# A change to a kernel

A Trainium2 kernel in Tile for eight cores. Each change is traced through the code before it is run; then its result is given, and at the end why.

## The inputs

From the reference program:

~~~python
kernel_name = 'mk_prb_d1_jaxref_r8_989fe9'
_drawn_inputs = setup_float32
def setup_float32(seed: int=0):
    np.random.seed(seed)
    _w = jnp.asarray
    def _L0_attn_setup():
        import jax, jax.numpy as jnp
        import numpy as np
        H = 16
        TOPK_RATIO = 0.05
        LN_EPS = 1e-05
        def _layernorm(t, gamma, beta):
            mu = t.mean(-1, keepdims=True)
            var = t.var(-1, keepdims=True)
            return (t - mu) * jax.lax.rsqrt(var + LN_EPS) * gamma + beta
        key = jax.random.key(0)
        ks = jax.random.split(key, 4)
        B, N, C = (2, 256, 128)
        x = jax.random.normal(ks[0], (B, N, C), dtype=jnp.float32)
        Wqkv = jax.random.normal(ks[1], (3 * C, C), dtype=jnp.float32) * (1.0 / np.sqrt(C))
        Wproj = jax.random.normal(ks[2], (C, C), dtype=jnp.float32) * (1.0 / np.sqrt(C))
        return {'x': x, 'Wqkv': Wqkv, 'bqkv': jnp.zeros((3 * C,), jnp.float32), 'q_gamma': jnp.ones((C // H,), jnp.float32), 'q_beta': jnp.zeros((C // H,), jnp.float32), 'k_gamma': jnp.ones((C // H,), jnp.float32), 'k_beta': jnp.zeros((C // H,), jnp.float32), 'alpha': jnp.full((H,), 0.5, jnp.float32), 'Wproj': Wproj, 'bproj': jnp.zeros((C,), jnp.float32)}
    _L0_attn_in = _L0_attn_setup()
    def _L0_ffn_setup():
        import jax, jax.numpy as jnp
        import numpy as np
        NUM_OPS, B, T, D = (8, 8, 64, 128)
        key = jax.random.key(0)
        k1, k2, k3, k4 = jax.random.split(key, 4)
        x = jax.random.normal(k1, (B, T, D), dtype=jnp.float32)
        W = jax.random.normal(k2, (NUM_OPS, D, D), dtype=jnp.float32) * 0.02
        b = jnp.zeros((NUM_OPS, D), dtype=jnp.float32)
        logits = 0.001 * jax.random.normal(k3, (NUM_OPS,), dtype=jnp.float32)
        u = jax.random.uniform(k4, (NUM_OPS,), dtype=jnp.float32, minval=1e-06, maxval=1.0 - 1e-06)
        return {'x': x, 'W': W, 'b': b, 'logits': logits, 'u': u}
    _L0_ffn_in = _L0_ffn_setup()
    _d = {'L0_attn_x': _L0_attn_in['x'], 'L0_attn_Wqkv': _L0_attn_in['Wqkv'], 'L0_attn_bqkv': _L0_attn_in['bqkv'], 'L0_attn_q_gamma': _L0_attn_in['q_gamma'], 'L0_attn_q_beta': _L0_attn_in['q_beta'], 'L0_attn_k_gamma': _L0_attn_in['k_gamma'], 'L0_attn_k_beta': _L0_attn_in['k_beta'], 'L0_attn_alpha': _L0_attn_in['alpha'], 'L0_attn_Wproj': _L0_attn_in['Wproj'], 'L0_attn_bproj': _L0_attn_in['bproj'], 'L0_ffn_W': _L0_ffn_in['W'], 'L0_ffn_b': _L0_ffn_in['b'], 'L0_ffn_logits': _L0_ffn_in['logits'], 'L0_ffn_u': _L0_ffn_in['u']}
    _x0 = _d['L0_attn_x']
    _d['L0_attn_x'] = jax.random.normal(jax.random.fold_in(jax.random.key(0), 1), (32, 256, 128), dtype=_x0.dtype)
    del _x0
    return _d
def setup_float32(seed=0):
    import zlib
    import numpy as np
    out = dict(_drawn_inputs(seed))
    spreads = {'L0_attn_bqkv': (0.0, 0.1),
     'L0_attn_q_gamma': (1.0, 0.2),
     'L0_attn_q_beta': (0.0, 0.1),
     'L0_attn_k_gamma': (1.0, 0.2),
     'L0_attn_k_beta': (0.0, 0.8),
     'L0_attn_alpha': (0.5, 0.6),
     'L0_attn_bproj': (0.0, 0.1),
     'L0_ffn_b': (0.0, 0.1)}
    factors = {}
    for name, (base, spread) in spreads.items():
        noise = np.random.default_rng([zlib.crc32(name.encode()), seed]).standard_normal(out[name].shape)
        drawn = base * np.exp(spread * noise) if base else spread * noise
        out[name] = jnp.asarray(drawn.astype(out[name].dtype))
    for name, factor in factors.items():
        out[name] = (out[name] * factor).astype(out[name].dtype)
    return out
def setup_inputs():
    return {k: jnp.asarray(v).astype(jnp.bfloat16) for k, v in setup_float32(0).items()}
~~~

## The kernel

This version passes the check below. Parts that the changes do not touch are left out, as marked.

~~~python
import numpy as np
import ml_dtypes
import concourse.bass as bass
from concourse import mybir
F32, F16, BF16, F32R, U16 = mybir.dt.float32, mybir.dt.float16, mybir.dt.bfloat16, mybir.dt.float32r, mybir.dt.uint16
ALU = mybir.AluOpType
AF = mybir.ActivationFunctionType
AX = mybir.AxisListType
NB = 4
SCALE = 1.0 / float(np.sqrt(8.0))
EPS = 1e-5
def input_shard_spec():
    return {"L0_attn_x": (("core_a", "core_b", "hbm"), None, None)}
def kernel(tc, ins, outs):
    nc = tc.nc
    V, A, G, T, S = nc.vector, nc.scalar, nc.gpsimd, nc.tensor, nc.sync
    x, out = ins["L0_attn_x"], outs[0]
    blk = (np.arange(128)[:, None] // 8 == np.arange(128)[None, :] // 8).astype(np.float32)
    eye = np.eye(128, dtype=np.float32)
    sel = np.zeros((128, 4, 128), np.float32)
    for g in range(4):
        for j in range(4):
# ... lines 23 to 33 left out
    with (
# ... lines 35 to 38 left out
        tc.tile_pool(name="dram", bufs=1, space=bass.MemoryType.DRAM) as dp,
    ):
        xts = [cp.tile([128, 2, 128], BF16, name=f"xt{b}") for b in range(NB)]
        S.dma_start(out=xts[0][:], in_=x[0].rearrange("(p t) c -> p t c", t=2))
        wq = cp.tile([128, 3, 128], BF16, name="wq")
        A.dma_start(out=wq[:], in_=ins["L0_attn_Wqkv"].rearrange("(s o) c -> o s c", s=3))
        k16 = cp.tile([128, 3, 128], F16, name="k16")
# ... lines 46 to 48 left out
        rw = cp.tile([1, 640], BF16, name="rw")
# ... lines 50 to 55 left out
        def row(nm, lo=0, n=None):
            a, m = off[nm]
            return rw[0:1, a + lo:a + lo + (m if n is None else n)]
        def load_row(eng, nm):
            eng.dma_start(out=row(nm), in_=ins[nm][:].unsqueeze(0))
        load_row(S, "L0_attn_bqkv")
        bavg = cp.tile([128, 128], F32R, name="bavg")
        for nm in ("L0_attn_k_gamma", "L0_attn_k_beta", "L0_attn_q_gamma", "L0_attn_q_beta"):
            load_row(S, nm)
        ksel = cp.tile([128, 2, 4, 128], F16, name="ksel")
# ... lines 66 to 68 left out
        wp_ = cp.tile([128, 128], BF16, name="wp_")
        S.dma_start(out=wp_[:], in_=ins["L0_attn_Wproj"][:, :])
        kexp = cp.tile([64, 512], F16, name="kexp")
# ... lines 72 to 75 left out
        fb = cp.tile([2, 128], BF16, name="fb")
        S.dma_start(out=fb[0:1], in_=ins["L0_attn_bproj"][:].unsqueeze(0))
        epst = cp.tile([128, 1], F32, name="epst")
        V.memset(epst[:], EPS)
        onec = cp.tile([128, 1], F32, name="onec")
        V.memset(onec[:], 1.0)
        e8 = cp.tile([128, 1], BF16, name="e8")
        V.memset(e8[:], 1e-8)
        ones = cp.tile([1, 256], BF16, name="ones")
        V.memset(ones[:], 1.0)
        ones2 = cp.tile([2, 128], BF16, name="ones2")
        V.memset(ones2[:], 1.0)
        KP = cp.tile([128, 4, 256], F16, name="KP")
        QP = [cp.tile([128, 4, 256], F16, name=f"QP{b}") for b in range(2)]
        QTM = [cp.tile([128, 2, 4, 4, 32], F16, name=f"QTM{b}") for b in range(2)]
        VP = [cp.tile([128, 2, 16, 9], BF16, name=f"VP{b}") for b in range(NB)]
        KE = [[cp.tile([128, 4, 256], F16, name=f"KE{b}{g}") for g in range(4)] for b in range(2)]
        KT = [[cp.tile([128, 4, 256], F16, name=f"KT{b}{g}") for g in range(4)] for b in range(2)]
        KD = [[cp.tile([128, 4, 128], F16, name=f"KD{b}{g}") for g in range(4)] for b in range(2)]
        KN = cp.tile([128, 4, 128], F16, name="KN")
        B8 = [cp.tile([128, 2, 4, 9], F32, name=f"B8{b}") for b in range(3)]
        for t_ in B8:
            V.memset(t_[:], 3.0e38)
        idr = cp.tile([128, 2, 128], F32R, name="idr")
        def zero(t_):
            G.memset(t_[:].rearrange("p j n -> p (j n)").bitcast(F32), 0.0)
        def zero_set(b):
            G.memset(QTM[b][:], 0.0)
            for k in (1, 2, 3) if b else (0,):
                G.memset(VP[k][:], 1.0)
            if b:
                zero(QP[b])
            for ts_ in (KD, KE, KT):
                for t_ in ts_[b]:
                    zero(t_)
                yield
        def set_rows(b, keys):
            for g in range(4):
                t_, (lo, n, i) = keys[b][g], (13, 1, 5) if keys is KE else (8, 5, 0)
                S.dma_start(out=t_[32 * g + lo:32 * g + lo + n], in_=ck16[i:i + n, :].rearrange("r (j n) -> r j n", j=4))
        for _ in zero_set(0):
# ... lines 117 to 119 left out
        wqk = cp.tile([128, 256], F16, name="wqk")
        bqk = cp.tile([128, 2], BF16, name="bqk")
        bqc = cp.tile([128, 2], F32, name="bqc")
        bqr = cp.tile([1, 256], F16, name="bqr")
        wv = cp.tile([128, 128], BF16, name="wv")
        gb = cp.tile([128, 4], F32, name="gb")
        pw = pp.tile([128, 512], F32, name="pw", tag="st", bufs=4)
        pc = pp.tile([128, 16], F32, name="pc", tag="st", bufs=4)
        rx = cp.tile([1, 4, 16, 8], BF16, name="rx")
        def first_consts():
            T.matmul(pw[:, 0:128], lhsT=wq[:, 0, :], rhs=cmat, start=True, stop=True)
            T.matmul(pw[:, 128:256], lhsT=wq[:, 1, :], rhs=cmat, start=True, stop=True)
            T.matmul(pw[:, 256:384], lhsT=wq[:, 2, :], rhs=ident, start=True, stop=True)
            for i in range(2):
                T.matmul(pc[:, i:i + 1], lhsT=row("L0_attn_bqkv", 128 * i, 128), rhs=ones[0:1, 0:1], start=True, stop=True)
            A.copy(out=wqk[:], in_=pw[:, 0:256])
            A.copy(out=bqk[:], in_=pc[:, 0:2])
        def more_consts():
            T.matmul(pc[:, 8:10], lhsT=cmat, rhs=bqk[:], start=True, stop=True)
            A.copy(out=bqc[:], in_=pc[:, 8:10])
            A.activation(bavg[:], bmask, AF.Copy, scale=0.125)
            V.tensor_copy(rx[:], row("L0_attn_q_gamma", 0, 32).rearrange("p (i d) -> p i d", i=4).unsqueeze(2).to_broadcast([1, 4, 16, 8]))
        def gain_consts():
            for i in range(4):
                T.matmul(pc[:, 2 + i:3 + i], lhsT=rx[0:1, i].rearrange("p a d -> p (a d)"), rhs=ones[0:1, 0:1], start=True, stop=True)
            V.tensor_copy(gb[:], pc[:, 2:6])
        def more_consts2():
            for i, c in enumerate((1.0, -1.0)):
                A.activation(idr[:, i, :], ident, AF.Copy, scale=c)
            A.copy(out=wv[:], in_=pw[:, 256:384])
            pb = pp.tile([1, 256], F32, name="pb", tag="sc", bufs=3)
            for i in range(2):
                T.matmul(pb[:, 128 * i:128 * i + 128], lhsT=bqk[:, i:i + 1], rhs=cmat, start=True, stop=True)
            A.copy(out=bqr[:], in_=pb[:])
        late = {}
        def late_consts():
            pw2 = pp.tile([128, 512], F32, name="ms", tag="st", bufs=4)
            T.matmul(pw2[:, 0:128], lhsT=wp_[:], rhs=ident, start=True, stop=True)
            wpt = cp.tile([128, 128], F32, name="wpt")
            A.copy(out=wpt[:], in_=pw2[:, 0:128])
            al = cp.tile([128, 6], F32, name="al")
            ax = cp.tile([1, 16, 8], BF16, name="ax")
            G.tensor_copy(ax[:], row("L0_attn_alpha").unsqueeze(2).to_broadcast([1, 16, 8]))
            yield 3
            pa = pp.tile([128, 32], F32, name="pa", tag="st", bufs=4)
            T.matmul(pa[:, 0:1], lhsT=ax[:].rearrange("p a d -> p (a d)"), rhs=ones[0:1, 0:1], start=True, stop=True)
            T.matmul(pa[:, 8:16], lhsT=ones[:, 0:128], rhs=row("L0_ffn_logits"), start=True, stop=True)
            T.matmul(pa[:, 16:24], lhsT=ones[:, 0:128], rhs=row("L0_ffn_u"), start=True, stop=True)
            lu = cp.tile([128, 2, 8], F32, name="lu")
            A.copy(out=lu[:].rearrange("p a b -> p (a b)"), in_=pa[:, 8:24])
            alb = cp.tile([128, 1], F32, name="alb")
            A.copy(out=alb[:], in_=pa[:, 0:1])
            yield 2
            A.activation(al[:, 0:1], alb[:], AF.Abs)
            A.activation(al[:, 2:3], alb[:], AF.Sign)
            A.activation(al[:, 1:2], al[:, 0:1], AF.Exp, scale=-1.0)
            lnu = cp.tile([128, 8], F32, name="lnu")
            A.activation(lnu[:], lu[:, 1, :], AF.Ln)
            yield 2
            lm = cp.tile([128, 8], F32, name="lm")
            V.max(out=lm[:], in_=lu[:, 0, :])
            yield 2
            A.activation(al[:, 3:4], al[:, 1:2], AF.Ln, bias=onec[:])
            A.activation(al[:, 3:4], al[:, 3:4], AF.Exp, scale=-1.0)
            el = cp.tile([128, 8], F32, name="el")
            A.activation(el[:], lu[:, 0, :], AF.Exp, bias=lm[:, 0:1], scale=-1.0)
            yield 2
            G.tensor_scalar(al[:, 3:4], al[:, 3:4], -0.5, al[:, 2:3], op0=ALU.add, op1=ALU.mult)
            G.tensor_scalar(al[:, 4:5], al[:, 3:4], 1.0, 0.5, op0=ALU.mult, op1=ALU.add)
            G.tensor_scalar(al[:, 5:6], al[:, 3:4], -1.0, 0.5, op0=ALU.mult, op1=ALU.add)
            for i, nm in ((4, "wpa"), (5, "wpn")):
                late[nm] = cp.tile([128, 128], BF16, name=nm)
                G.tensor_scalar(late[nm][:], wpt[:], al[:, i:i + 1], 1.0, op0=ALU.mult, op1=ALU.mult)
            sc = cp.tile([128, 8], F32, name="sc")
            G.tensor_tensor(sc[:], el[:], lnu[:], op=ALU.mult)
            yield 6
            sm = cp.tile([128, 8], F32, name="sm")
            V.max(out=sm[:], in_=sc[:])
            si = cp.tile([128, 8], mybir.dt.uint32, name="si")
            V.max_index(out=si[:], in_max=sm[:], in_values=sc[:])
            yield
            idx = S.value_load(si[0:1, 0:1], min_val=0, max_val=7)
            wf = cp.tile([128, 128], BF16, name="wf")
            S.dma_start(out=wf[:], in_=ins["L0_ffn_W"][bass.ds(idx, 1)].rearrange("o d e -> d (o e)"))
            S.dma_start(out=fb[1:2], in_=ins["L0_ffn_b"][bass.ds(idx, 1), :])
            late.update(wf=wf)
        st = {}
        every = [cp.tile([128, 8, 256], BF16, name=f"every{b}") for b in range(NB)]
        def fill_keys(b, dst):
            for g in range(4):
                st[b]["fill"](dst[b % 2][g], g, 0, 256, 512)
        def moments(b):
            mv = st.setdefault(b, {})["mv"] = cp.tile([128, 2, 2], F32, name=f"mv{b}")
            bs = bp.tile([128, 2, 6], F32, name="bs")
            for t in range(2):
                V.bn_stats(out=bs[:, t, :], in_=xts[b][:, t, :])
            for t in range(2):
                V.bn_aggr(out=mv[:, t, :], in_=bs[:, t, :])
        def prologue(b):
# ... lines 219 to 221 left out
            W = 1 if E0 else 2
# ... lines 223 to 228 left out
            rs = bp.tile([128, 2], F32, name="rs")
# ... lines 230 to 232 left out
            xn = bp.tile([128, 2, 128], F16, name="xn")
            for t in range(2):
                (V if E0 else G).tensor_scalar(xn[:, t, :], xt[:, t, :], mv[:, t, 0:1], rs[:, t:t + 1], op0=ALU.subtract, op1=ALU.mult)
            yield W if b < 2 else 3
            pt = pp.tile([128, 2, 128], F16, name="pt", tag="st", bufs=4)
            xnT = s["xnT"] = bp.tile([128, 256], F16, name="xnT", bufs=4)
            for t in range(2):
                T.transpose(pt[:, t, :], xn[:, t, :], ident)
            A.copy(out=xnT[:], in_=pt[:])
            yield W
            q3 = bp.tile([128, 640], F16, name="q3")
            qk = q3[:, 0:512].rearrange("p (i n) -> p i n", i=2)
            def affine(eng, i):
                eng.tensor_scalar(qk[:, i, :], qn[:, i, :], gb[:, i:i + 1], gb[:, 2 + i:3 + i], op0=ALU.mult, op1=ALU.add)
            if E0:
                pqs, sqs, pvs, rqs, qns = {}, {}, {}, {}, {}
                for i in (1, 0):
                    pqs[i] = pp.tile([128, 256], F32, name="pq", tag="st", bufs=4)
                    T.matmul(pqs[i][:], lhsT=wqk[:, 128 * i:128 * i + 128], rhs=xnT[:], start=True, stop=True)
                for i in (1, 0):
                    sqs[i] = bp.tile([128, 256], F32R, name=f"sq{i}", bufs=1)
                    A.activation(sqs[i][:], pqs[i][:], AF.Square, bias=bqc[:, i:i + 1])
                yield W
                for i in (1, 0):
                    pvs[i] = pp.tile([128, 256], F32, name="pv", tag="sc", bufs=3)
                    T.matmul(pvs[i][:], lhsT=bavg[:], rhs=sqs[i][:], start=True, stop=True)
                for i in (1, 0):
                    rqs[i] = bp.tile([128, 256], F32, name=f"rq{i}", bufs=1)
                    A.activation(rqs[i][:], pvs[i][:], AF.Ln, bias=epst[:])
                    A.activation(rqs[i][:], rqs[i][:], AF.Exp, scale=-0.5)
                yield W
                for i in (1, 0):
                    qns[i] = bp.tile([128, 256], F32, name=f"qn{i}", bufs=1)
                    V.scalar_tensor_tensor(qns[i][:], pqs[i][:], bqc[:, i:i + 1], rqs[i][:], op0=ALU.add, op1=ALU.mult)
                    V.tensor_scalar(qk[:, i, :], qns[i][:], gb[:, i:i + 1], gb[:, 2 + i:3 + i], op0=ALU.mult, op1=ALU.add)
                yield W
            else:
                pq = pp.tile([128, 2, 256], F32, name="pq", tag="st", bufs=4)
                sq = bp.tile([128, 2, 256], F32R, name="sq", bufs=1)
                rq = bp.tile([128, 2, 256], F32, name="rq", bufs=1)
                qn = bp.tile([128, 2, 256], F32, name="qn", bufs=1)
                qc = bp.tile([128, 2, 256], F32, name="qc", bufs=1)
                for i in (1, 0):
                    T.matmul(pq[:, i, :], lhsT=wqk[:, 128 * i:128 * i + 128], rhs=xnT[:], start=True, stop=False)
                    T.matmul(pq[:, i, :], lhsT=bqr[:, 128 * i:128 * i + 128], rhs=ones[:], start=False, stop=True)
                A.activation(sq[:], pq[:], AF.Square)
                A.copy(out=qc[:], in_=pq[:])
                yield W
                pv = pp.tile([128, 2, 256], F32, name="pv", tag="st", bufs=4)
                for i in (1, 0):
                    T.matmul(pv[:, i, :], lhsT=bavg[:], rhs=sq[:, i, :], start=True, stop=True)
                A.activation(rq[:], pv[:], AF.Ln, bias=epst[:])
                A.activation(rq[:], rq[:], AF.Exp, scale=-0.5)
                yield W
# ... lines 287 to 291 left out
                    yield 1
                yield W - 1
            def pad_out(i, j0, n, eng=A):
                pz = pp.tile([128, 2, 256], F32, name="pz", tag="st", bufs=4)
                for k in range(n):
                    T.matmul(pz[:, k, :], lhsT=ksel[:, 1 - i, j0 + k, :], rhs=qk[:, i, :], start=True, stop=True)
                dst = (KP if i else QP[0])[:, j0:j0 + n, :]
                if i:
                    A.copy(out=dst, in_=pz[:, 0:n, :])
                elif eng is V:
                    V.tensor_copy(dst, pz[:, 0:n, :])
                else:
                    A.copy(out=dst, in_=pz[:, 0:n, :])
            def negate(eng, j0, n):
                eng.tensor_scalar(KN[:, j0:j0 + n, :], KP[:, j0:j0 + n, 0:128], -1.0, 1.0, op0=ALU.mult, op1=ALU.mult)
            def spread(first):
                if first:
                    for g in range(4):
                        lo = 32 * g
                        S.dma_start(out=KD[0][g][lo:lo + 8], in_=KP[lo:lo + 8, :, 128:256])
                        S.dma_start(out=KD[0][g][lo + 16:lo + 24], in_=KN[lo:lo + 8])
                for g in range(4):
                    lo = 32 * g
                    S.dma_start(out=(KE if first else KT)[0][g][lo:lo + 8], in_=KP[lo:lo + 8])
# ... lines 316 to 332 left out
            else:
                D = dp.tile([128, 640], F16, name=f"D{b}")
                S.dma_start(out=D[:], in_=q3[:])
                def fill(dst, g, lo, c0, c1):
                    S.dma_start(out=dst[32 * g + lo:32 * g + lo + 8],
                                in_=D[32 * g:32 * g + 32, c0:c1].rearrange("(j d) n -> d j n", j=4))
# ... lines 339 to 351 left out
                else:
                    yield 5 if b == 2 else 2
            yield W1
            ptk = pp.tile([128, 2, 2, 128], F16, name="ptk", tag="st", bufs=4)
            for t in range(2):
                for i in range(2):
                    T.transpose(ptk[:, t, i, :], qk[:, i, 128 * t:128 * t + 128], ident)
            qtm = QTM[b % 2]
            tks = bp.tile([128, 2, 2, 128], F16, name="tks")
            A.copy(out=tks[:], in_=ptk[:])
            yield W3
            for t in range(2):
                G.tensor_copy(qtm[:, t, :, :, 0:8].rearrange("p j g d -> p g j d"),
                              tks[:, t, 0, :].rearrange("p (g j d) -> p g j d", g=4, j=4))
            mx = bp.tile([128, 64], F16, name="mx")
            V.tensor_reduce(mx[:], tks[:].rearrange("p t i (h d) -> p (t i h) d", d=8), axis=AX.X, op=ALU.max)
            yield W1
            pmx = pp.tile([64, 128], F16, name="pmx", tag="st", bufs=4)
            T.transpose(pmx[:], mx[:], ident)
            mxT = bp.tile([64, 128], F16, name="mxT")
            A.copy(out=mxT[:], in_=pmx[:])
            pvv = pp.tile([128, 2, 128], F32, name="pvv", tag="st", bufs=4)
            for t in range(2):
                T.matmul(pvv[:, t, :], lhsT=xnT[:, 128 * t:128 * t + 128], rhs=wv[:], start=True, stop=False)
                T.matmul(pvv[:, t, :], lhsT=ones[:, 0:128], rhs=row("L0_attn_bqkv", 256, 128), start=False, stop=True)
            vp = VP[b]
            s["vp"] = True
            A.copy(out=vp[:, :, :, 0:8], in_=pvv[:].rearrange("p t (h d) -> p t h d", d=8))
            yield 2
            pls = pp.tile([128, 2, 2, 128], F32, name="pls", tag="st", bufs=4)
            for t in range(2):
                T.matmul(pls[:, t].rearrange("p i c -> p (i c)"), lhsT=mxT[:], rhs=kexp[:, 256 * t:256 * t + 256], start=True, stop=False, skip_group_check=True)
                for i in range(2):
                    T.matmul(pls[:, t, i, :], lhsT=qk[:, i, 128 * t:128 * t + 128], rhs=ident, start=False, stop=True, skip_group_check=True)
            ex = bp.tile([128, 2, 2, 128], F16, name="ex")
            A.activation(ex[:], pls[:], AF.Exp)
            yield 2
            sk = bp.tile([128, 2, 16], F32, name="sk")
            h4 = bp.tile([128, 2, 16, 4], F32, name="h4", bufs=1)
            h2 = bp.tile([128, 2, 16, 2], F32, name="h2", bufs=1)
            exk = ex[:, :, 1, :].rearrange("p t (h d) -> p t h d", d=8)
            G.tensor_tensor(h4[:], exk[:, :, :, 0:4], exk[:, :, :, 4:8], op=ALU.add)
            G.tensor_tensor(h2[:], h4[:, :, :, 0:2], h4[:, :, :, 2:4], op=ALU.add)
            G.tensor_tensor(sk[:], h2[:, :, :, 0], h2[:, :, :, 1], op=ALU.add)
            pe = pp.tile([128, 2, 128], F16, name="pe", tag="st", bufs=4)
            for t in range(2):
                T.transpose(pe[:, t, :], ex[:, t, 0, :], ident)
            eqT = bp.tile([128, 256], F16, name="eqT")
            A.copy(out=eqT[:], in_=pe[:])
            yield W3
            A.activation(sk[:], sk[:], AF.Ln)
            A.activation(sk[:], sk[:], AF.Exp, scale=-1.0)
            yield W1
            kf = bp.tile([128, 2, 16, 8], F16, name="kf")
            for t in range(2):
                G.tensor_tensor(kf[:, t], ex[:, t, 1, :].rearrange("p (h d) -> p h d", d=8),
                                sk[:, t, :].unsqueeze(2).to_broadcast([128, 16, 8]), op=ALU.mult)
            yield W3
            pkv = pp.tile([128, 144], F32, name="pkv", tag="st", bufs=4)
            for t in range(2):
                T.matmul(pkv[:], lhsT=kf[:, t].rearrange("p h d -> p (h d)"), rhs=vp[:, t].rearrange("p h d -> p (h d)"), start=(t == 0), stop=(t == 1))
            kvs = bp.tile([128, 16, 9], F32, name="kvs")
            A.copy(out=kvs[:].rearrange("p h d -> p (h d)"), in_=pkv[:])
            yield W1
            kvb = bp.tile([128, 128], BF16, name="kvb")
            ks = bp.tile([128, 1], F32, name="ks")
            ksb = bp.tile([128, 128], F16, name="ksb")
            G.tensor_scalar(ks[:], kvs[:, 0, 8:9], 1.0, 1e-6, op0=ALU.mult, op1=ALU.add)
            G.tensor_tensor(kvb[:].rearrange("p (h d) -> p h d", d=8), kvs[:, :, 0:8], bmask.rearrange("p (h d) -> p h d", d=8), op=ALU.mult)
            G.tensor_scalar(ksb[:], bmask, ks[:], 1.0, op0=ALU.mult, op1=ALU.mult)
            yield W3
            pl = pp.tile([128, 2, 256], F32, name="pl", tag="st", bufs=4)
            T.matmul(pl[:, 0, :], lhsT=kvb[:], rhs=eqT[:], start=True, stop=True)
            T.matmul(pl[:, 1, :], lhsT=ksb[:], rhs=eqT[:], start=True, stop=True)
            rl = bp.tile([128, 256], F32, name="rl", bufs=1)
            A.activation(rl[:], pl[:, 1, :], AF.Ln)
            A.activation(rl[:], rl[:], AF.Exp, scale=-1.0)
            pls = bp.tile([128, 256], F32, name="pls", bufs=1)
            A.copy(out=pls[:], in_=pl[:, 0, :])
            yield 2
            ol = s["ol"] = bp.tile([128, 256], BF16, name="ol", bufs=3)
            G.tensor_tensor(ol[:], pls[:], rl[:], op=ALU.mult)
        U = {}
        NU = 4 * NB
        NH = 4 * NU
        def pairs(n):
            u, g = divmod(n, 4)
            if u == NU - 1:
                return [(g // 2, g % 2 * 2 + k) for k in range(2)]
            return [(0, g), (1, g)]
        def diff(n, cnt=2):
            if n < 8 and cnt == 2:
                diff(n, 1)
                diff(n + 1, 1)
                return
            pd = pp.tile([128, 2, 2, 128], F32, name="dd", tag="st", bufs=4)
            for k in range(cnt):
                u = (n + k) // 4
                b, j = divmod(u, 4)
                for h, (t, g) in enumerate(pairs(n + k)):
                    q, lo = QP[b % 2][:, j, 128 * t:128 * t + 128], 32 * g
                    if cnt == 1:
                        T.matmul(pd[:, k, h, :], lhsT=q[lo:lo + 8], rhs=KP[lo:lo + 8, j, 128:256], start=True, stop=False, skip_group_check=True)
                        T.matmul(pd[:, k, h, :], lhsT=q[lo:lo + 8], rhs=KN[lo:lo + 8, j, :], start=False, stop=True, skip_group_check=True)
                    else:
                        T.matmul(pd[:, k, h, :], lhsT=q, rhs=KD[b % 2][g][:, j, :], start=True, stop=True, skip_group_check=True)
            r = wp.tile([128, cnt, 2, 128], F32R, name=f"r{cnt}", bufs=4)
            A.activation(r[:], pd[:, 0:cnt], AF.Relu)
            for k in range(cnt):
                U["r", n + k] = r[:, k]
        def scores(n):
            u, g = divmod(n, 4)
            b, j = divmod(u, 4)
            if g == 0:
                U[u] = dict(m8=wp.tile([128, 2, 4, 16], F32, name="m8"), es={})
            ps = U[u]["ps", g] = pp.tile([128, 2, 256], F32, name="sc", tag="sc", bufs=3)
            for h, (t, g) in enumerate(pairs(n)):
                q, lo = QP[b % 2][:, j, 128 * t:128 * t + 128], 32 * g
                if u < 2:
                    T.matmul(ps[:, h, :], lhsT=q[lo:lo + 8], rhs=KP[lo:lo + 8, j, :], start=(h == 0), stop=(n < 2), skip_group_check=True)
                else:
                    T.matmul(ps[:, h, :], lhsT=q, rhs=KE[b % 2][g][:, j, :], start=(h == 0), stop=False, skip_group_check=True)
            r = U.pop(("r", n), None)
            for i in range(2 if r is not None else 0):
                T.matmul(ps[:, :, 128 * i:128 * i + 128], lhsT=idr[:, i, :], rhs=r, start=False, stop=True, skip_group_check=True)
        def topk(n, other=()):
# ... lines 478 to 482 left out
            s2 = wp.tile([128, 2, w], F32, name=f"s2{w}", bufs=2 if full else 4)
# ... lines 484 to 501 left out
        def stats(u, t0=0, t1=2):
# ... lines 503 to 506 left out
            mn = wp.tile([128, n, 2, 7], F32, name="mn")
# ... lines 508 to 513 left out
            vw = wp.tile([128, t1 - t0, 4, 2], F32, name="vw")
# ... lines 515 to 520 left out
        def stats_t(u, t0=0, t1=2):
            b, j = divmod(u, 4)
            qtm = QTM[b % 2]
            n = t1 - t0
            pqa = pp.tile([128, n, 128], F16, name="pqa", tag="st", bufs=4)
            for t in range(t0, t1):
                T.transpose(pqa[:, t - t0, :], qtm[:, t, j].rearrange("p g r -> p (g r)"), ident)
            qa = U[u]["qa", t0] = wp.tile([128, 128 * n], F16, name=f"qa{n}", bufs=3 if n == 2 else 2)
            A.copy(out=qa[:], in_=pqa[:].rearrange("p t n -> p (t n)"))
        def keys_by_queries(n, dst, keys):
            u, g = divmod(n, 4)
            b, j = divmod(u, 4)
            for h, (t, g) in enumerate(pairs(n)):
                kp = keys[b % 2][g][:, j, :]
                if u == NU - 1:
                    for mh in range(2):
                        T.matmul(dst[:, h, 128 * mh:128 * mh + 128], lhsT=kp[:, 128 * mh:128 * mh + 128], rhs=U[u]["qa", t][:], start=True, stop=True)
                else:
                    T.matmul(dst[:, h, :], lhsT=kp[:, 128 * h:128 * h + 128], rhs=U[u]["qa", 0][:], start=True, stop=True)
        def wexp(n):
            u, g = divmod(n, 4)
            pE = pp.tile([128, 2, 256], F32, name="st", tag="st", bufs=4)
            keys_by_queries(n, pE, KE)
            e = wp.tile([128, 2, 256], F16, name="e", bufs=16)
            A.activation(e[:], pE[:], AF.Exp, scale=SCALE)
            U[u]["es"][g] = [e]
        def wsel_(n, on_dve, tag="st"):
            u, g = divmod(n, 4)
            pT = pp.tile([128, 2, 256], F32, name=tag, tag=tag, bufs=4 if tag == "st" else 3)
            keys_by_queries(n, pT, KT)
            em = wp.tile([128, 2, 256], F16, name="em", bufs=12)
            e = U[u]["es"][g][0]
            if on_dve:
                V.scalar_tensor_tensor(em[:], pT[:], 0.0, e[:], op0=ALU.is_ge, op1=ALU.mult)
            else:
                sg = wp.tile([128, 2, 256], U16, name="sg", bufs=6)
                A.activation(sg[:], pT[:], AF.Sign)
                G.tensor_tensor(em[:].bitcast(U16), e[:].bitcast(U16), sg[:], op=ALU.mult)
            U[u]["es"][g].append(em)
        def av_mm(n, passes=(0, 1)):
# ... lines 561 to 563 left out
            if "av" not in st[b]:
                st[b]["av"] = pp.tile([128, 2, 16, 9], F32, name="av", tag="av", bufs=1)
                st[b]["first"] = True
            av, es = st[b]["av"], U[u]["es"][g]
            for k in passes:
                for h, (t, gg) in enumerate(pairs(n)):
                    head = 4 * gg + j
                    for mh in range(2):
# ... lines 572 to 574 left out
                            lhsT, tt = es[k][:, mh, 128 * h:128 * h + 128], h
                        if n >= NH - 2:
                            if "last" not in st[b]:
                                st[b]["last"] = pp.tile([128, 4, 9], F32, name="avl", tag="st", bufs=4)
                                st[b]["first"] = True
                            at = st[b]["last"][:, gg, :]
                        else:
                            at = av[:, tt, head, :]
                        dst, rhs = (at, VP[b][:, mh, head, :]) if k else (at[:, 8:9], e8[:])
                        T.matmul(dst, lhsT=lhsT, rhs=rhs, start=st[b].pop("first", False), stop=k == 1 and mh == 1, skip_group_check=True)
        def epilogue(b, cc):
            s = st[b]
            tail = b == NB - 1
            pf = None
            def proj_pre():
                nonlocal pf
                pf = pp.tile([128, 2, 128], F32, name="pf", tag="st", bufs=4)
                for t in range(2):
                    T.matmul(pf[:, t, :], lhsT=s["xnT"][:, 128 * t:128 * t + 128], rhs=late["wf"][:], start=(t == 0), stop=False, skip_group_check=True)
                    T.matmul(pf[:, t, :], lhsT=ident, rhs=xts[b][:, t, :], start=False, stop=False, skip_group_check=True)
                    T.matmul(pf[:, t, :], lhsT=ones2[:], rhs=fb[:], start=False, stop=b >= NB - 2, skip_group_check=True)
            def linear(dst, t, start):
                T.matmul(dst, lhsT=s["ol"][:, 128 * t:128 * t + 128], rhs=late["wpn"][:], start=start, stop=False, skip_group_check=True)
            def send(fin):
                sender(b, cc, fin)
            if b >= NB - 2:
                proj_pre()
                pre = bp.tile([128, 2, 128], F32, name="pre")
# ... lines 603 to 605 left out
            rd = bp.tile([128, 2, 16], F32, name="rd", bufs=1)
            o1 = bp.tile([128, 2, 16, 8], BF16, name="o1", bufs=1)
            oT = bp.tile([128, 2, 128], BF16, name="oT")
            fin = bp.tile([128, 2, 128], BF16, name="fin")
            def recip(t0, t1):
                A.activation(rd[:, t0:t1], av[:, t0:t1, :, 8], AF.Ln)
                A.activation(rd[:, t0:t1], rd[:, t0:t1], AF.Exp, scale=-1.0)
            def turn(po, t, dst):
                T.matmul(dst, lhsT=o1[:, t].rearrange("p h d -> p (h d)"), rhs=ident, start=True, stop=True, skip_group_check=True)
            if tail:
                avj, rdj, o1j = (x_.rearrange("p t (g j) d -> p t g j d", j=4) for x_ in (av[:], rd[:].unsqueeze(3), o1[:]))
                parts = ((0, slice(0, 4)), (1, slice(0, 3)))
                for t, js in parts:
                    r_ = rdj[:, t, :, js, 0]
                    A.activation(r_, avj[:, t, :, js, 8], AF.Ln)
                    A.activation(r_, r_, AF.Exp, scale=-1.0)
                yield
                avl = s["last"]
                pfs = [pp.tile([128, 128], F32, name="pf", tag="st", bufs=4) for _ in range(2)]
                for t in range(2):
                    linear(pfs[t][:], t, True)
                yield
                for t, js in parts:
                    V.tensor_tensor(o1j[:, t, :, js], avj[:, t, :, js, 0:8], rdj[:, t, :, js].to_broadcast([128, 4, js.stop, 8]), op=ALU.mult)
                V.reciprocal(rdj[:, 1, :, 3, 0], avl[:, :, 8])
                V.tensor_tensor(o1j[:, 1, :, 3], avl[:, :, 0:8], rdj[:, 1, :, 3].to_broadcast([128, 4, 8]), op=ALU.mult)
                for t in range(2):
                    po = pp.tile([128, 128], F32, name="po", tag="st", bufs=4)
                    turn(None, t, po[:])
                    A.copy(out=oT[:, t], in_=po[:])
                for t in range(2):
                    T.matmul(pfs[t][:], lhsT=oT[:, t], rhs=late["wpa"][:], start=False, stop=True, skip_group_check=True)
                    V.tensor_tensor(fin[:, t], pfs[t][:], pre[:, t], op=ALU.add)
                send(fin)
                return
            recip(0, 2)
            an = bp.tile([128, 2, 16, 8], F32, name="an", bufs=1)
            A.copy(out=an[:], in_=av[:, :, :, 0:8])
            yield
            G.tensor_tensor(o1[:], an[:], rd[:].unsqueeze(3).to_broadcast([128, 2, 16, 8]), op=ALU.mult)
            yield
            yield
            po = pp.tile([128, 2, 128], F32, name="po", tag="st", bufs=4)
            for t in range(2):
                turn(po, t, po[:, t])
            A.copy(out=oT[:], in_=po[:])
            yield
            if b == NB - 2:
                pf = pp.tile([128, 2, 128], F32, name="pf", tag="st", bufs=4)
            else:
                proj_pre()
            for t in range(2):
                linear(pf[:, t, :], t, b == NB - 2 and t == 0)
                T.matmul(pf[:, t, :], lhsT=oT[:, t], rhs=late["wpa"][:], start=False, stop=True, skip_group_check=True)
            if b == NB - 2:
                yield
                V.tensor_tensor(fin[:], pf[:], pre[:], op=ALU.add)
            else:
                A.copy(out=fin[:], in_=pf[:])
            send(fin)
        def sender(b, cc, fin):
            cc.remote_dma_broadcast_einops(every[b][:], fin[:].rearrange("p t c -> p (t c)"), remote_sem=cc.sems[b], repeat="R p f -> S p R f")
            cc.wait_inc(cc.sems[b], 16, acquire=[every[b][:]])
            S.dma_start(out=out.rearrange("(r b) (p t) c -> b p r (t c)", b=NB, t=2)[b], in_=every[b][:])
        LU = NU - 1
# ... lines 671 to 686 left out
        ):
            pro0, pro1 = prologue(0), prologue(1)
            for k in range(9):
# ... lines 690 to 701 left out
                if k == 8:
                    scores(1)
                    diff(2)
            diff(4)
            gens = [[pro0, 0], [pro1, 0], [zero_set(1), 0]]
            for i in range(NH):
                u, g = divmod(i, 4)
                if i + 2 < NH:
                    scores(i + 2)
                for b in (2, 3):
                    if i == 16 * b - 27:
                        gens.append([prologue(b), i])
# ... lines 714 to 795 left out
~~~

## The check

Each version is built for the chip and then run in the instruction-level simulator with its race detector on. The run must end, and the outputs must be finite and agree with the reference within bounds. A version can fail by a data race, a semaphore race, a deadlock, NaN or inf, wrong values, a read of memory that it has not written, or a refusal by the build. The simulator fills memory that was never written with NaN and refuses most reads of bytes that still belong to an earlier tile. Tile gives a tile its slot at its first write; tiles of one tag take their slots in the order in which the code first writes them, while other ready work may be reordered; a deadlock over slots is found when the kernel is built.

## Change 1, to the kernel above

~~~diff
--- before.py
+++ after.py
@@ -123,8 +123,8 @@
         bqr = cp.tile([1, 256], F16, name="bqr")
         wv = cp.tile([128, 128], BF16, name="wv")
         gb = cp.tile([128, 4], F32, name="gb")
-        pw = pp.tile([128, 512], F32, name="pw", tag="st", bufs=4)
-        pc = pp.tile([128, 16], F32, name="pc", tag="st", bufs=4)
+        pw = pp.tile([128, 512], F32, name="pw", tag="st", bufs=3)
+        pc = pp.tile([128, 16], F32, name="pc", tag="av", bufs=1)
         rx = cp.tile([1, 4, 16, 8], BF16, name="rx")
         def first_consts():
             T.matmul(pw[:, 0:128], lhsT=wq[:, 0, :], rhs=cmat, start=True, stop=True)
@@ -147,13 +147,13 @@
             for i, c in enumerate((1.0, -1.0)):
                 A.activation(idr[:, i, :], ident, AF.Copy, scale=c)
             A.copy(out=wv[:], in_=pw[:, 256:384])
-            pb = pp.tile([1, 256], F32, name="pb", tag="sc", bufs=3)
+            pb = pp.tile([1, 256], F32, name="pb", tag="sc", bufs=4)
             for i in range(2):
                 T.matmul(pb[:, 128 * i:128 * i + 128], lhsT=bqk[:, i:i + 1], rhs=cmat, start=True, stop=True)
             A.copy(out=bqr[:], in_=pb[:])
         late = {}
         def late_consts():
-            pw2 = pp.tile([128, 512], F32, name="ms", tag="st", bufs=4)
+            pw2 = pp.tile([128, 512], F32, name="ms", tag="st", bufs=3)
             T.matmul(pw2[:, 0:128], lhsT=wp_[:], rhs=ident, start=True, stop=True)
             wpt = cp.tile([128, 128], F32, name="wpt")
             A.copy(out=wpt[:], in_=pw2[:, 0:128])
@@ -161,7 +161,7 @@
             ax = cp.tile([1, 16, 8], BF16, name="ax")
             G.tensor_copy(ax[:], row("L0_attn_alpha").unsqueeze(2).to_broadcast([1, 16, 8]))
             yield 3
-            pa = pp.tile([128, 32], F32, name="pa", tag="st", bufs=4)
+            pa = pp.tile([128, 32], F32, name="pa", tag="st", bufs=3)
             T.matmul(pa[:, 0:1], lhsT=ax[:].rearrange("p a d -> p (a d)"), rhs=ones[0:1, 0:1], start=True, stop=True)
             T.matmul(pa[:, 8:16], lhsT=ones[:, 0:128], rhs=row("L0_ffn_logits"), start=True, stop=True)
             T.matmul(pa[:, 16:24], lhsT=ones[:, 0:128], rhs=row("L0_ffn_u"), start=True, stop=True)
@@ -234,7 +234,7 @@
             for t in range(2):
                 (V if E0 else G).tensor_scalar(xn[:, t, :], xt[:, t, :], mv[:, t, 0:1], rs[:, t:t + 1], op0=ALU.subtract, op1=ALU.mult)
             yield W if b < 2 else 3
-            pt = pp.tile([128, 2, 128], F16, name="pt", tag="st", bufs=4)
+            pt = pp.tile([128, 2, 128], F16, name="pt", tag="st", bufs=3)
             xnT = s["xnT"] = bp.tile([128, 256], F16, name="xnT", bufs=4)
             for t in range(2):
                 T.transpose(pt[:, t, :], xn[:, t, :], ident)
@@ -247,14 +247,14 @@
             if E0:
                 pqs, sqs, pvs, rqs, qns = {}, {}, {}, {}, {}
                 for i in (1, 0):
-                    pqs[i] = pp.tile([128, 256], F32, name="pq", tag="st", bufs=4)
+                    pqs[i] = pp.tile([128, 256], F32, name="pq", tag="st", bufs=3)
                     T.matmul(pqs[i][:], lhsT=wqk[:, 128 * i:128 * i + 128], rhs=xnT[:], start=True, stop=True)
                 for i in (1, 0):
                     sqs[i] = bp.tile([128, 256], F32R, name=f"sq{i}", bufs=1)
                     A.activation(sqs[i][:], pqs[i][:], AF.Square, bias=bqc[:, i:i + 1])
                 yield W
                 for i in (1, 0):
-                    pvs[i] = pp.tile([128, 256], F32, name="pv", tag="sc", bufs=3)
+                    pvs[i] = pp.tile([128, 256], F32, name="pv", tag="sc", bufs=4)
                     T.matmul(pvs[i][:], lhsT=bavg[:], rhs=sqs[i][:], start=True, stop=True)
                 for i in (1, 0):
                     rqs[i] = bp.tile([128, 256], F32, name=f"rq{i}", bufs=1)
@@ -267,7 +267,7 @@
                     V.tensor_scalar(qk[:, i, :], qns[i][:], gb[:, i:i + 1], gb[:, 2 + i:3 + i], op0=ALU.mult, op1=ALU.add)
                 yield W
             else:
-                pq = pp.tile([128, 2, 256], F32, name="pq", tag="st", bufs=4)
+                pq = pp.tile([128, 2, 256], F32, name="pq", tag="st", bufs=3)
                 sq = bp.tile([128, 2, 256], F32R, name="sq", bufs=1)
                 rq = bp.tile([128, 2, 256], F32, name="rq", bufs=1)
                 qn = bp.tile([128, 2, 256], F32, name="qn", bufs=1)
@@ -278,7 +278,7 @@
                 A.activation(sq[:], pq[:], AF.Square)
                 A.copy(out=qc[:], in_=pq[:])
                 yield W
-                pv = pp.tile([128, 2, 256], F32, name="pv", tag="st", bufs=4)
+                pv = pp.tile([128, 2, 256], F32, name="pv", tag="st", bufs=3)
                 for i in (1, 0):
                     T.matmul(pv[:, i, :], lhsT=bavg[:], rhs=sq[:, i, :], start=True, stop=True)
                 A.activation(rq[:], pv[:], AF.Ln, bias=epst[:])
@@ -292,7 +292,7 @@
                     yield 1
                 yield W - 1
             def pad_out(i, j0, n, eng=A):
-                pz = pp.tile([128, 2, 256], F32, name="pz", tag="st", bufs=4)
+                pz = pp.tile([128, 2, 256], F32, name="pz", tag="st", bufs=3)
                 for k in range(n):
                     T.matmul(pz[:, k, :], lhsT=ksel[:, 1 - i, j0 + k, :], rhs=qk[:, i, :], start=True, stop=True)
                 dst = (KP if i else QP[0])[:, j0:j0 + n, :]
@@ -352,7 +352,7 @@
                 else:
                     yield 5 if b == 2 else 2
             yield W1
-            ptk = pp.tile([128, 2, 2, 128], F16, name="ptk", tag="st", bufs=4)
+            ptk = pp.tile([128, 2, 2, 128], F16, name="ptk", tag="st", bufs=3)
             for t in range(2):
                 for i in range(2):
                     T.transpose(ptk[:, t, i, :], qk[:, i, 128 * t:128 * t + 128], ident)
@@ -363,14 +363,15 @@
             for t in range(2):
                 G.tensor_copy(qtm[:, t, :, :, 0:8].rearrange("p j g d -> p g j d"),
                               tks[:, t, 0, :].rearrange("p (g j d) -> p g j d", g=4, j=4))
+            yield 1 if E0 else 2
             mx = bp.tile([128, 64], F16, name="mx")
             V.tensor_reduce(mx[:], tks[:].rearrange("p t i (h d) -> p (t i h) d", d=8), axis=AX.X, op=ALU.max)
             yield W1
-            pmx = pp.tile([64, 128], F16, name="pmx", tag="st", bufs=4)
+            pmx = pp.tile([64, 128], F16, name="pmx", tag="st", bufs=3)
             T.transpose(pmx[:], mx[:], ident)
             mxT = bp.tile([64, 128], F16, name="mxT")
             A.copy(out=mxT[:], in_=pmx[:])
-            pvv = pp.tile([128, 2, 128], F32, name="pvv", tag="st", bufs=4)
+            pvv = pp.tile([128, 2, 128], F32, name="pvv", tag="st", bufs=3)
             for t in range(2):
                 T.matmul(pvv[:, t, :], lhsT=xnT[:, 128 * t:128 * t + 128], rhs=wv[:], start=True, stop=False)
                 T.matmul(pvv[:, t, :], lhsT=ones[:, 0:128], rhs=row("L0_attn_bqkv", 256, 128), start=False, stop=True)
@@ -378,7 +379,7 @@
             s["vp"] = True
             A.copy(out=vp[:, :, :, 0:8], in_=pvv[:].rearrange("p t (h d) -> p t h d", d=8))
             yield 2
-            pls = pp.tile([128, 2, 2, 128], F32, name="pls", tag="st", bufs=4)
+            pls = pp.tile([128, 2, 2, 128], F32, name="pls", tag="st", bufs=3)
             for t in range(2):
                 T.matmul(pls[:, t].rearrange("p i c -> p (i c)"), lhsT=mxT[:], rhs=kexp[:, 256 * t:256 * t + 256], start=True, stop=False, skip_group_check=True)
                 for i in range(2):
@@ -393,7 +394,7 @@
             G.tensor_tensor(h4[:], exk[:, :, :, 0:4], exk[:, :, :, 4:8], op=ALU.add)
             G.tensor_tensor(h2[:], h4[:, :, :, 0:2], h4[:, :, :, 2:4], op=ALU.add)
             G.tensor_tensor(sk[:], h2[:, :, :, 0], h2[:, :, :, 1], op=ALU.add)
-            pe = pp.tile([128, 2, 128], F16, name="pe", tag="st", bufs=4)
+            pe = pp.tile([128, 2, 128], F16, name="pe", tag="st", bufs=3)
             for t in range(2):
                 T.transpose(pe[:, t, :], ex[:, t, 0, :], ident)
             eqT = bp.tile([128, 256], F16, name="eqT")
@@ -407,7 +408,7 @@
                 G.tensor_tensor(kf[:, t], ex[:, t, 1, :].rearrange("p (h d) -> p h d", d=8),
                                 sk[:, t, :].unsqueeze(2).to_broadcast([128, 16, 8]), op=ALU.mult)
             yield W3
-            pkv = pp.tile([128, 144], F32, name="pkv", tag="st", bufs=4)
+            pkv = pp.tile([128, 144], F32, name="pkv", tag="st", bufs=3)
             for t in range(2):
                 T.matmul(pkv[:], lhsT=kf[:, t].rearrange("p h d -> p (h d)"), rhs=vp[:, t].rearrange("p h d -> p (h d)"), start=(t == 0), stop=(t == 1))
             kvs = bp.tile([128, 16, 9], F32, name="kvs")
@@ -420,7 +421,7 @@
             G.tensor_tensor(kvb[:].rearrange("p (h d) -> p h d", d=8), kvs[:, :, 0:8], bmask.rearrange("p (h d) -> p h d", d=8), op=ALU.mult)
             G.tensor_scalar(ksb[:], bmask, ks[:], 1.0, op0=ALU.mult, op1=ALU.mult)
             yield W3
-            pl = pp.tile([128, 2, 256], F32, name="pl", tag="st", bufs=4)
+            pl = pp.tile([128, 2, 256], F32, name="pl", tag="st", bufs=3)
             T.matmul(pl[:, 0, :], lhsT=kvb[:], rhs=eqT[:], start=True, stop=True)
             T.matmul(pl[:, 1, :], lhsT=ksb[:], rhs=eqT[:], start=True, stop=True)
             rl = bp.tile([128, 256], F32, name="rl", bufs=1)
@@ -444,7 +445,7 @@
                 diff(n, 1)
                 diff(n + 1, 1)
                 return
-            pd = pp.tile([128, 2, 2, 128], F32, name="dd", tag="st", bufs=4)
+            pd = pp.tile([128, 2, 2, 128], F32, name="dd", tag="st", bufs=3)
             for k in range(cnt):
                 u = (n + k) // 4
                 b, j = divmod(u, 4)
@@ -464,7 +465,7 @@
             b, j = divmod(u, 4)
             if g == 0:
                 U[u] = dict(m8=wp.tile([128, 2, 4, 16], F32, name="m8"), es={})
-            ps = U[u]["ps", g] = pp.tile([128, 2, 256], F32, name="sc", tag="sc", bufs=3)
+            ps = U[u]["ps", g] = pp.tile([128, 2, 256], F32, name="sc", tag="sc", bufs=4)
             for h, (t, g) in enumerate(pairs(n)):
                 q, lo = QP[b % 2][:, j, 128 * t:128 * t + 128], 32 * g
                 if u < 2:
@@ -522,7 +523,7 @@
             b, j = divmod(u, 4)
             qtm = QTM[b % 2]
             n = t1 - t0
-            pqa = pp.tile([128, n, 128], F16, name="pqa", tag="st", bufs=4)
+            pqa = pp.tile([128, n, 128], F16, name="pqa", tag="st", bufs=3)
             for t in range(t0, t1):
                 T.transpose(pqa[:, t - t0, :], qtm[:, t, j].rearrange("p g r -> p (g r)"), ident)
             qa = U[u]["qa", t0] = wp.tile([128, 128 * n], F16, name=f"qa{n}", bufs=3 if n == 2 else 2)
@@ -539,14 +540,14 @@
                     T.matmul(dst[:, h, :], lhsT=kp[:, 128 * h:128 * h + 128], rhs=U[u]["qa", 0][:], start=True, stop=True)
         def wexp(n):
             u, g = divmod(n, 4)
-            pE = pp.tile([128, 2, 256], F32, name="st", tag="st", bufs=4)
+            pE = pp.tile([128, 2, 256], F32, name="st", tag="st", bufs=3)
             keys_by_queries(n, pE, KE)
             e = wp.tile([128, 2, 256], F16, name="e", bufs=16)
             A.activation(e[:], pE[:], AF.Exp, scale=SCALE)
             U[u]["es"][g] = [e]
         def wsel_(n, on_dve, tag="st"):
             u, g = divmod(n, 4)
-            pT = pp.tile([128, 2, 256], F32, name=tag, tag=tag, bufs=4 if tag == "st" else 3)
+            pT = pp.tile([128, 2, 256], F32, name=tag, tag=tag, bufs=3 if tag == "st" else 4)
             keys_by_queries(n, pT, KT)
             em = wp.tile([128, 2, 256], F16, name="em", bufs=12)
             e = U[u]["es"][g][0]
@@ -575,7 +576,7 @@
                             lhsT, tt = es[k][:, mh, 128 * h:128 * h + 128], h
                         if n >= NH - 2:
                             if "last" not in st[b]:
-                                st[b]["last"] = pp.tile([128, 4, 9], F32, name="avl", tag="st", bufs=4)
+                                st[b]["last"] = pp.tile([128, 4, 9], F32, name="avl", tag="st", bufs=3)
                                 st[b]["first"] = True
                             at = st[b]["last"][:, gg, :]
                         else:
@@ -588,7 +589,7 @@
             pf = None
             def proj_pre():
                 nonlocal pf
-                pf = pp.tile([128, 2, 128], F32, name="pf", tag="st", bufs=4)
+                pf = pp.tile([128, 2, 128], F32, name="pf", tag="st", bufs=3)
                 for t in range(2):
                     T.matmul(pf[:, t, :], lhsT=s["xnT"][:, 128 * t:128 * t + 128], rhs=late["wf"][:], start=(t == 0), stop=False, skip_group_check=True)
                     T.matmul(pf[:, t, :], lhsT=ident, rhs=xts[b][:, t, :], start=False, stop=False, skip_group_check=True)
@@ -621,7 +622,7 @@
                     A.activation(r_, r_, AF.Exp, scale=-1.0)
                 yield
                 avl = s["last"]
-                pfs = [pp.tile([128, 128], F32, name="pf", tag="st", bufs=4) for _ in range(2)]
+                pfs = [pp.tile([128, 128], F32, name="pf", tag="st", bufs=3) for _ in range(2)]
                 for t in range(2):
                     linear(pfs[t][:], t, True)
                 yield
@@ -630,7 +631,7 @@
                 V.reciprocal(rdj[:, 1, :, 3, 0], avl[:, :, 8])
                 V.tensor_tensor(o1j[:, 1, :, 3], avl[:, :, 0:8], rdj[:, 1, :, 3].to_broadcast([128, 4, 8]), op=ALU.mult)
                 for t in range(2):
-                    po = pp.tile([128, 128], F32, name="po", tag="st", bufs=4)
+                    po = pp.tile([128, 128], F32, name="po", tag="st", bufs=3)
                     turn(None, t, po[:])
                     A.copy(out=oT[:, t], in_=po[:])
                 for t in range(2):
@@ -645,13 +646,13 @@
             G.tensor_tensor(o1[:], an[:], rd[:].unsqueeze(3).to_broadcast([128, 2, 16, 8]), op=ALU.mult)
             yield
             yield
-            po = pp.tile([128, 2, 128], F32, name="po", tag="st", bufs=4)
+            po = pp.tile([128, 2, 128], F32, name="po", tag="st", bufs=3)
             for t in range(2):
                 turn(po, t, po[:, t])
             A.copy(out=oT[:], in_=po[:])
             yield
             if b == NB - 2:
-                pf = pp.tile([128, 2, 128], F32, name="pf", tag="st", bufs=4)
+                pf = pp.tile([128, 2, 128], F32, name="pf", tag="st", bufs=3)
             else:
                 proj_pre()
             for t in range(2):
@@ -706,8 +707,9 @@
             gens = [[pro0, 0], [pro1, 0], [zero_set(1), 0]]
             for i in range(NH):
                 u, g = divmod(i, 4)
-                if i + 2 < NH:
-                    scores(i + 2)
+                for m in (2, 3) if i == 0 else (3,):
+                    if i + m < NH:
+                        scores(i + m)
                 for b in (2, 3):
                     if i == 16 * b - 27:
                         gens.append([prologue(b), i])
~~~

### Trace

**Step 1. Hunks in order.**
- `pw` keeps tag `st`, now `bufs=3`. `pc` moves from `st` to tag `av`, `bufs=1`.
- `pb` and E0's `pv` stay on `sc`, now `bufs=4`. `ms`, `pa`, `pt`, both `pq`, the other `pv`, `pz` and `ptk` stay on `st`, now 3.
- A new `yield 1 if E0 else 2` stands between the `G.tensor_copy` into `qtm` and the `mx` reduction.
- `pmx`, `pvv`, the PSUM `pls`, `pe`, `pkv`, `pl` and `dd`: `st`, 3. `scores`: `sc`, 4.
- `pqa` and `wexp`: `st`, 3. `wsel_`: 3 if `st`, otherwise 4.
- `avl`, `pf` (`proj_pre`), `pfs`, both `po` and the `pf` of batch `NB - 2`: `st`, 3.
- The main loop emits `scores(i + 3)`; at i = 0 it emits `scores(2)` and `scores(3)`.

**Step 2. PSUM space.** Before, the printed tags took st 4 + sc 3 + av 1 = 8 banks. After, they take 3 + 4 + 1 = 8. The largest `sc` tile, `[128, 2, 256]` F32, is 2048 B, exactly one bank. `pc` needs 64 B, and the `av` tile `[128, 2, 16, 9]` needs 1152 B, so that tag remains one bank. The Trainium skill's page on PSUM gives 8 banks of 2 KiB per partition. Space fits. Every printed tile carries a consistent count for its tag, `wsel_` included, since the numbers in its conditional were swapped.

**Step 3. `pc` in the `av` slot.** Could `pc` block the attention accumulator? `pc` is written in `first_consts`, `more_consts` and `gain_consts`. Its last reader is `V.tensor_copy(gb[:], pc[:, 2:6])`. `gb` feeds `qk`, which feeds the queries, keys and scores, so the code must emit that read before any `av` write that uses exponentials. Nothing that `pc` needs comes from tag `av`. The slot frees, then `av` takes it. `av` itself opens with `start=st[b].pop("first", False)`, so old has-written bits in that bank are cleared by its first matmul.

**Step 4. Setup with three `st` slots.** `pw` holds a slot until `A.copy(out=wv[:], in_=pw[:, 256:384])`. E0 needs `pt`, released by the `xnT` copy, then two `pq` tiles held across two yields: `pw` + 2 = 3. Is there a cycle if batch 1's `pt` is asked for meanwhile? Both `pq` tiles end at `V.scalar_tensor_tensor(qns[i]...)`, which needs `rqs`, which needs `pv` on `sc`. No later `st` tile lies on that path. `pw` ends at an Act copy that needs only `pw`. A later `st` tile therefore waits, but other ready work may go ahead of it, so the slots free.

In `sc`, two `pv` tiles and `pb` fit in four slots, and each ends at an Act read.

**Step 5. Depth of `scores`.** First trips: `scores(0)` lies in the omitted part and `scores(1)` at k == 8. At i = 0, `scores(2)` and `scores(3)` give live tiles 0, 1, 2, 3, which is four slots. At i = 1, `scores(4)` needs the slot of score 0, whose consumer is `topk`. At i = 30, `scores(33)` joins 30, 31 and 32: four again. At i = 60, `scores(63)` is the last; 61 to 63 fail `i + m < NH`. No index is emitted twice or skipped: 2 and 3 at i = 0, then 4 to 63. One more tile of lookahead is matched by one more slot.

**Step 6. Are the `diff` results there in time?** `r = U.pop(("r", n), None)` silently omits the correction if `diff` has not yet run, and that would give wrong values. Before the loop, `diff(2)` gives r2 and r3, and `diff(4)` gives r4 and r5. So i = 0 uses 2 and 3, i = 1 uses 4, i = 2 uses 5. At i = 3, `scores(6)` needs `diff(6)` emitted by i = 2; formerly i = 3 sufficed. The call inside the loop is left out. With a pair every two iterations and `diff(4)` already placed before i = 0, the next pair at i = 0, 1 or 2 meets the new need. The printed code shows no failure, but this bound is one iteration tighter.

The `r1` ring has four buffers. r2 and r3 now both have their readers emitted in i = 0, so r7 reuses a buffer whose reader comes earlier than before.

**Step 7. Keys one iteration earlier.** `scores(16)` now runs at i = 13 and reads `QP[1]` and `KE[1]`; `scores(32)` runs at i = 29, with `prologue(2)` appended at i = 5. Could the fill follow the read in the code? The fill lines and generator stepping are left out. `diff(16)` reads `QP[1]` and `KD[1]` and had to precede `scores(16)` at i = 14 already, so part of the operands was early by then. `KE` is not settled by that. The new yield comes after the branch in which `fill` is defined and after the `qtm` copy, so it does not postpone code before it.

**Step 8. The new yield.** `tks` is written before it and read by `V.tensor_reduce` after it; the name is local to the generator and the tile stays live through its last reader. `mx`, `vp` and `ol` come one or two trips later. Does any consumer run before them? `av_mm` has omitted opening lines, while `s["vp"] = True` marks the point at which `VP` is written. `ol` is read by `linear` only in an epilogue, and `st[b]["ol"]` missing would be a Python error. The stepping is partly left out; the printed lines show no consumer that comes too soon.

**Step 9. The tail on three `st` slots.** This is the tightest place. `avl` is one tile and the `pfs` tiles are two: 3 of 3. Then `po` for t = 0 needs a fourth. `pfs` cannot end before `T.matmul(pfs[t][:], lhsT=oT[:, t] ...)`, which needs `oT`, which needs `po`. So `po` must get `avl`'s slot. The last reader of `avl` is `V.tensor_tensor(o1j[:, 1, :, 3], avl[:, :, 0:8] ...)`, emitted before `po` and dependent on no later `st` tile. It frees one. `po` for t = 1 needs the slot again: `A.copy(out=oT[:, t], in_=po[:])` for t = 0 frees it. Allocation draws on free slots, so the two `pfs` slots need not rotate.

**Step 10. Final selections against `pfs`.** `avl`'s last matmul needs `em` from the last `wsel_`. If that `pT` were on `st` and first written after both `pfs`, all three slots would wait in a ring. Its call is left out. `wsel_` has a parameter `tag="st"` whose other value is `sc`, free once scores end, which is what such a call would use. `proj_pre`'s `pf` for the tail is complete at its own stop, and `pre` is filled before the yields; the copying lines are left out. No printed line forms the ring.

**Step 11. Other pairs.** For batch 2's epilogue, `po` ends at the `oT` copy before `pf` is first written. For batches 0 and 1 `proj_pre` likewise follows that copy. In `diff`, `wexp`, `wsel_` and `stats_t`, each `st` tile ends at one engine read. Three slots suffice there, at some cost in overlap.

**Step 12. Weighing.** No printed line yields a certain fault. The first possible failure is a deadlock over `st` at build time in the tail; next is a missing `r` giving wrong values. The riskiest new access is `po` in the tail, closed by the `avl` read that precedes it. The changes agree with each other: bank total, lookahead and slots. The forecast is a pass, with the omitted loop as the chief doubt.

Verdict before the run: it passes the check (chance of passing: 70 in 100).

### Result

The version passed the check.

## Why change 1 passed

A near version deadlocked:

~~~text
concourse.bass_interp.DeadlockException: Deadlock detected!
Tile pq_267 (needed by I-268, InstMatmult from kernel.py::251) is waiting for a slot of tag 'st' of pool 'ps' (bufs=3); all of that tag's slots are held by pc_219, pq_265, pw_218.
If the tiles on a line above must be live at the same time, raise bufs= for their tag or give some of them another tag.
Core 0, ins I-272, InstActivation from kernel.py::254 deadlocked waiting for instruction I-268, InstMatmult from kernel.py::251 to complete in instruction I-272
Core 0, ins I-274, InstMatmult from kernel.py::258 deadlocked waiting for instruction I-268, InstMatmult from kernel.py::251 to start in instruction I-274
[cut]
~~~

From that version to this one:

~~~diff
--- before.py
+++ after.py
@@ -125,5 +125,5 @@
         gb = cp.tile([128, 4], F32, name="gb")
         pw = pp.tile([128, 512], F32, name="pw", tag="st", bufs=3)
-        pc = pp.tile([128, 16], F32, name="pc", tag="st", bufs=3)
+        pc = pp.tile([128, 16], F32, name="pc", tag="av", bufs=1)
         rx = cp.tile([1, 4, 16, 8], BF16, name="rx")
         def first_consts():
@@ -364,4 +364,5 @@
                 G.tensor_copy(qtm[:, t, :, :, 0:8].rearrange("p j g d -> p g j d"),
                               tks[:, t, 0, :].rearrange("p (g j d) -> p g j d", g=4, j=4))
+            yield 1 if E0 else 2
             mx = bp.tile([128, 64], F16, name="mx")
             V.tensor_reduce(mx[:], tks[:].rearrange("p t i (h d) -> p (t i h) d", d=8), axis=AX.X, op=ALU.max)
~~~

The change could most easily have broken where E0 holds both `pq` tiles with three `st` slots. `pqs[1]` and `pqs[0]` are written one after the other, and each stays live to `V.scalar_tensor_tensor(qns[i][:], pqs[i][:], ...)`. `pw` still holds a slot then: the message lists `pw_218` among the holders, and its printed last reader is the `wv` copy. That makes 1 + 2 = 3, the whole tag.

The line that keeps it right is `pc = pp.tile([128, 16], F32, name="pc", tag="av", bufs=1)`. In the near version `pc` stood on `st`, so the need was four of three. Its message says so: `pq_267` waits while `pc_219`, `pq_265` and `pw_218` hold all slots. I-274 then waits for I-268 to start. By the source lines, 258 and 251, this is E0's `pv` matmul behind the stalled `pq` matmul. Without `pv` there is no `rqs`, so `pq_265` does not reach its last reader. The readers that would free `pc` and `pw` did not come in time; where their functions are called is left out. The other line that differs, the `yield`, stands after the `pq` and `qns` lines of `prologue` and takes no slot.

The original kernel had `pc` on `st` too, but `bufs=4` covered `pw`, `pc` and two `pq`. The rule, from the message, is that a tag needs at least as many slots as it has tiles live at the same time. In `av`, `pc` is done before the accumulator, which waits for exponentials that depend on `gb`.

On a chip. No chip run of this version is shown, and a pass in the simulator leaves that open.

The trace in hindsight. Step 4 decided it: "`pw` + 2 = 3" is the right count, and step 3 covers the moved `pc`. The false part of step 4 is its general reason, "A later `st` tile therefore waits, but other ready work may go ahead of it, so the slots free". In the near run I-274 waits for I-268 to start, so a matmul that lacks a slot did hold a later one.

Step 12 puts the first possible failure "in the tail"; the near version jams in setup, at `pq`.

Steps 6, 7, 8 and 10 rested on left-out lines: the `diff` calls, the key fills, the stepping and the `wsel_` calls. The pass settles these doubts for the simulator: no slot ring in the tail, no missing `r` and no early read of keys that mattered.

To carry over. When a tag loses a slot, count the tiles live at once at its first crowded point, long-lived setup tiles included, and where an engine's order is fixed, as in a `tc.manual_schedule` region, do not count on later work of the same engine passing a write that waits for a slot.
